# A change to a kernel

A Trainium2 kernel in Tile. Each change is traced through the code before it is run; then its result is given, and at the end why.

## The inputs

From the reference program:

~~~python
kernel_name = 'mk_gnn_resnorm_d2_gnn_r16_d9120f'
def setup_inputs(seed: int=0):
    np.random.seed(seed)
    _w = jnp.asarray
    def _rec_inputs():
        import jax
        import jax.numpy as jnp
        _gk = jax.random.key(seed)
        x = -0.0003713 + 1 * jax.random.normal(jax.random.fold_in(_gk, 1), (6250, 256), jnp.float32)
        src = jax.random.randint(jax.random.fold_in(_gk, 2), (100000,), 0, 6250, jnp.int32)
        dst = jnp.minimum((6250 * jax.random.uniform(jax.random.fold_in(_gk, 3), (100000,)) ** 2.0).astype(jnp.int32), 99999)
        _o = jnp.argsort(dst, stable=True)
        src = src[_o]
        dst = dst[_o]
        edge_type_8 = jax.random.randint(jax.random.fold_in(_gk, 12), (100000,), 0, 8, jnp.int32)
        return (x, src, dst, edge_type_8)
    x, src, dst, edge_type_8 = _rec_inputs()
    def _L0_gnn_setup():
        import jax, jax.numpy as jnp
        import numpy as np
        N, E, D, R, L = (3125, 15625, 256, 8, 3)
        key = jax.random.key(seed)
        k = jax.random.split(key, 7)
        scale = 1.0 / np.sqrt(D)
        x = jax.random.normal(k[0], (N, D), dtype=jnp.float32)
        edge_index = jax.random.randint(k[1], (2, E), 0, N, dtype=jnp.int64)
        edge_type = jax.random.randint(k[2], (E,), 0, R, dtype=jnp.int64)
        W_rel = jax.random.normal(k[3], (L, R, D, D), dtype=jnp.float32) * scale
        W_root = jax.random.normal(k[4], (L, D, D), dtype=jnp.float32) * scale
        bias = jax.random.normal(k[5], (L, D), dtype=jnp.float32) * 0.02
        return {'x': x, 'edge_index': edge_index, 'edge_type': edge_type, 'W_rel': W_rel, 'W_root': W_root, 'bias': bias}
    _L0_gnn_all = _L0_gnn_setup()
    _L0_gnn_in = {k: v for k, v in _L0_gnn_all.items() if k in ('W_rel', 'W_root', 'bias')}
    del _L0_gnn_all
    def _L1_gnn_setup():
        import jax, jax.numpy as jnp
        import numpy as np
        N, IN_CH, HEADS, OUT_CH, E = (3125, 256, 4, 64, 50000)
        key = jax.random.key(seed)
        k1, k2, k3, k4, k5 = jax.random.split(key, 5)
        x = jax.random.normal(k1, (N, IN_CH), dtype=jnp.float32)
        edge_index = jax.random.randint(k2, (2, E), 0, N, dtype=jnp.int64)
        bw = float(np.sqrt(6.0 / (IN_CH + HEADS * OUT_CH)))
        ba = float(np.sqrt(6.0 / (HEADS + OUT_CH)))
        weight = jax.random.uniform(k3, (IN_CH, HEADS * OUT_CH), jnp.float32, -bw, bw)
        attn_l = jax.random.uniform(k4, (HEADS, OUT_CH), jnp.float32, -ba, ba)
        attn_r = jax.random.uniform(k5, (HEADS, OUT_CH), jnp.float32, -ba, ba)
        return {'x': x, 'edge_index': edge_index, 'weight': weight, 'attn_l': attn_l, 'attn_r': attn_r}
    _L1_gnn_all = _L1_gnn_setup()
    _L1_gnn_in = {k: v for k, v in _L1_gnn_all.items() if k in ('weight', 'attn_l', 'attn_r')}
    del _L1_gnn_all
    return {'x': x, 'src': src, 'dst': dst, 'edge_type_8': edge_type_8, 'L0_gnn_W_rel': _L0_gnn_in['W_rel'], 'L0_gnn_W_root': _L0_gnn_in['W_root'], 'L0_gnn_bias': _L0_gnn_in['bias'], 'L1_gnn_weight': _L1_gnn_in['weight'], 'L1_gnn_attn_l': _L1_gnn_in['attn_l'], 'L1_gnn_attn_r': _L1_gnn_in['attn_r']}
~~~

## The kernel

This version passes the check below. Parts that the changes do not touch are left out, as marked.

~~~python
import math
from contextlib import ExitStack
import concourse.bass as bass
import concourse.tile as tile
from concourse import bass_isa, mybir
from concourse.bass import ds
from concourse.masks import make_identity
from concourse._compat import with_exitstack
F32 = mybir.dt.float32
I32 = mybir.dt.int32
BF16 = mybir.dt.bfloat16
AF = mybir.ActivationFunctionType
ALU = mybir.AluOpType
AX = mybir.AxisListType
PSUM = bass.MemoryType.PSUM
DRAM = bass.MemoryType.DRAM
DVE = mybir.EngineType.DVE
P = 128
EPS = 1e-5
GT = 4
# ... lines 21 to 35 stand in the diff
LEAD = 6
GWIN = 256
# ... lines 38 to 44 stand in the diff
        self.CH = (self.T + P - 1) // P
        self.W = []
        for c in range(self.CH * P // WB):
            f = min(1.0, (c + 1) * WB * P / E)
            step = 2.0 * N * f / E
# ... lines 50 to 61 stand in the diff
        return self.reach(range(self.TH, tm)) & self.reach(range(tm, self.T))
    def order(self):
        g = [list(range(k, min(k + GT, self.T))) for k in range(self.TH, self.T, GT)][::-1]
        a = [[t for t in k if t >= self.TM] for k in g if k[-1] >= self.TM]
        b = [[t for t in k if t < self.TM] for k in g if k[0] < self.TM]
        n = max(1, len(b) - LEAD)
        seq, k = [], 0
        for i, g in enumerate(b):
            while k < len(a) and k * n <= i * len(a):
                seq.append((0, a[k]))
                k += 1
            seq.append((1, g))
        return seq + [(0, g) for g in a[k:]]
    def hot_high(self, t):
        return self.N * ((P * (t + 1) + NEAR) / self.E) ** 2
    def hot_low(self, t):
        return self.N * (max(0, P * t - NEAR) / self.E) ** 2 - 1.0
    def hot_tiles(self, n):
        return [t for t in range(self.TH)
                if self.hot_low(t) - 0.01 <= n <= self.hot_high(t) + 0.01]
    def high(self, t):
        return max(self.N * ((P * (t + 1) + MARGIN) / self.E) ** 2, 127.0)
    def low(self, t):
        return self.N * (max(0.0, P * t - MARGIN) / self.E) ** 2 - 1.0
# ... lines 86 to 99 left out
    bias: bass.AP,
    weight: bass.AP,
    attn_l: bass.AP,
    attn_r: bass.AP,
    out: bass.AP,
):
    nc = tc.nc
    N, D = x.shape
    E = src.shape[0]
# ... lines 109 to 115 stand in the diff
    const = ctx.enter_context(tc.tile_pool(name="const", bufs=1))
    dram = ctx.enter_context(tc.tile_pool(name="dram", bufs=1, space=DRAM))
    xs = [x] + [dram.tile([N, D], F32, name=f"x{l}") for l in range(1, L)]
    xb = [None] + [dram.tile([N, 3 * D // 2], F32, name=f"xb{l}") for l in range(1, L)]
    flag = const.tile([1, 1], I32, name="flag")
    fast(tc, const, pl, x, xs, xb, src, dst, edge_type, w_rel, w_root, bias, weight,
         attn_l, attn_r, out, flag)
    bad = nc.values_load(flag[0:1, 0:1], min_val=0, max_val=6 * T + P)
    with tc.If(bad > 0):
        general(tc, x, src, dst, edge_type, w_rel, w_root, bias, weight, attn_l, attn_r, out)
def fast(tc, const, pl, x, xs, xb, src, dst, edge_type, w_rel, w_root, bias, weight,
         attn_l, attn_r, out, flag):
    nc = tc.nc
    N, D = x.shape
    E = src.shape[0]
    L, R = w_rel.shape[0], w_rel.shape[1]
    H, DH = attn_l.shape
    KC = D // P
    NT, T, CH, WMAX = pl.NT, pl.T, pl.CH, pl.WMAX
    KR = KC * R
    with ExitStack() as top:
        tab = top.enter_context(tc.tile_pool(name="tab", bufs=1))
        ident = tab.tile([P, P], F32, name="ident")
        idx = tab.tile([P, CH * P], I32, name="idx")
        key = tab.tile([P, CH * P], F32, name="key")
        pos = tab.tile([1, CH * P], I32, name="pos")
        iota_p = tab.tile([P, 1], F32, name="iota_p")
        eps = tab.tile([P, 1], F32, name="eps")
        bias_b = tab.tile([P, L, D], F32, name="bias_b")
        w1x = tab.tile([P, KC, D + 2 * H], F32, name="w1x")
        altab = tab.tile([P, NT, H], F32, name="altab")
        al3 = tab.tile([P, 3, NT, H], BF16, name="al3")
        ga = tab.tile([P, NT, H], F32, name="ga")
# ... lines 149 to 155 stand in the diff
        hl = tab.tile([P, pl.TH], F32, name="hl")
        dram = top.enter_context(tc.tile_pool(name="lanes", bufs=1, space=DRAM))
        lane = dram.tile([NT * P], I32, name="lane")
        with tc.tile_pool(name="ps_p", bufs=2, space=PSUM) as ps_p:
            tables(tc, pl, ps_p, src, dst, edge_type, ident, idx, key, pos, iota, iota_p,
                   lane, hk, hl, hif, dt, flag, R, H)
        y = dram.tile([NT * P, D], F32, name="y")
        with ExitStack() as s:
            wp = s.enter_context(tc.tile_pool(name="wp", bufs=1))
            sp = s.enter_context(tc.tile_pool(name="sp", bufs=1))
            xp = s.enter_context(tc.tile_pool(name="xp", bufs=3))
            ps_w = s.enter_context(tc.tile_pool(name="ps_w", bufs=4, space=PSUM))
            ps_d = s.enter_context(tc.tile_pool(name="ps_d", bufs=2, space=PSUM))
            ps_t = s.enter_context(tc.tile_pool(name="ps_t", bufs=1, space=PSUM))
            S = [sp.tile([P, KR, n * P + PAD], F32, name=f"S{f}") for f, n in enumerate(NS)]
            hold = {j: sp.tile([P, D], F32, name=f"hold{j}") for j in sorted(pl.shared(pl.TM))}
            nc.vector.memset(eps, EPS)
            for t in S:
                nc.scalar.memzero(t)
            nc.sync.dma_start(bias_b, bias.rearrange("l d -> (l d)").partition_broadcast(P))
            with tc.tile_pool(name="fold", bufs=2) as fp:
                fold_weights(tc, fp, w1x, weight, attn_l, attn_r)
            def load_w(l):
                q = nc.sync if l else nc.scalar
                wr = wp.tile([P, KC, R, D], F32, name="wr")
                wo = wp.tile([P, KC, D], F32, name="wo")
                for k in range(KC):
                    q.dma_start(
# ... lines 184 to 194 stand in the diff
                    with ExitStack() as u:
# ... lines 196 to 203 stand in the diff
        with tc.manual_schedule():
            attention(tc, pl, opn, A, al3, ga, hif, dt, yT0, iota, ident, eps, w1x, altab, y, out, H)
def tables(tc, pl, ps_t, src, dst, edge_type, ident, idx, key, pos, iota, iota_p, lane, hk, hl,
           hif, dt, flag, R, H):
    nc = tc.nc
    E, NT, T, CH, WMAX = pl.E, pl.NT, pl.T, pl.CH, pl.WMAX
    TF = E // P
    with tc.tile_pool(name="prep", bufs=1) as prep:
        make_identity(nc, ident)
        row = prep.tile([P, iota.shape[1]], F32, name="row")
        nc.gpsimd.iota(row, pattern=[[1, iota.shape[1]]], base=0, channel_multiplier=0,
                       allow_small_or_imprecise_dtypes=True)
        nc.gpsimd.iota(iota_p, pattern=[[0, 1]], base=0, channel_multiplier=1,
                       allow_small_or_imprecise_dtypes=True)
        tn = prep.tile([P, CH], F32, name="tn")
        nc.gpsimd.iota(tn, pattern=[[P, CH]], base=0, channel_multiplier=1,
                       allow_small_or_imprecise_dtypes=True)
        nc.scalar.copy(iota, row)
        raw, flt = [], []
        for i, (a, eng) in enumerate(((src, nc.sync), (dst, nc.scalar), (edge_type, nc.sync))):
# ... lines 224 to 229 left out
            if TF < T:
                eng.dma_start(r[n:n + 1, CH - 1], a[E - P:E].unsqueeze(0))
# ... lines 232 to 236 left out
            raw.append(r)
            flt.append(prep.tile([P, CH, P], F32, name=f"flt{i}"))
        sf, df, tf = flt
        parts = [(max(0, CH - 2), CH)]
        while parts[-1][0]:
            parts.append((max(0, parts[-1][0] - 4), parts[-1][0]))
        def turned(o, f, c0, c1):
            pt = ps_t.tile([P, 4 * P], F32, name="pt")
            for c in range(c0, c1):
                nc.tensor.transpose(pt[:, (c - c0) * P:(c - c0 + 1) * P], f[:, c], ident)
            nc.vector.tensor_copy(o[:, c0 * P:c1 * P], pt[:, :(c1 - c0) * P])
        for c0, c1 in parts:
            nc.vector.tensor_copy(sf[:, c0:c1], raw[0][:, c0:c1])
            turned(idx, sf, c0, c1)
        wm = prep.tile([P, CH], F32, name="wm")
        for b, w in enumerate(pl.W):
# ... lines 253 to 256 left out
        lim = float(pl.N) / float(E) ** 2
# ... lines 258 to 261 left out
        nc.vector.tensor_tensor(most, most, wm, ALU.subtract)
# ... lines 263 to 272 left out
        at = prep.tile([P, CH], F32, name="at")
# ... lines 274 to 279 left out
        def place(o, c0, c1):
            m0, m1 = pl.TM // P, (pl.TM + P - 1) // P
# ... lines 282 to 285 left out
            if m0 < m1 and c0 <= m0 < c1:
# ... lines 287 to 289 left out
                nc.vector.tensor_scalar(m, tn[:, m0:m1], float(pl.TM) - 0.5, None, op0=ALU.is_gt)
                nc.vector.tensor_tensor(up, up, o[:, m0:m1], ALU.subtract)
                nc.vector.scalar_tensor_tensor(o[:, m0:m1], up, m, o[:, m0:m1],
                                               op0=ALU.mult, op1=ALU.add)
        for c0, c1 in parts:
            nc.vector.tensor_copy(df[:, c0:c1], raw[1][:, c0:c1])
            nc.scalar.copy(tf[:, c0:c1], raw[2][:, c0:c1])
            nc.vector.tensor_reduce(lo[:, c0:c1], df[:, c0:c1], AX.X, ALU.min)
            nc.vector.tensor_tensor(
                sf[:, c0:c1], df[:, c0:c1],
                lo[:, c0:c1].unsqueeze(2).to_broadcast([P, c1 - c0, P]), ALU.subtract)
# ... lines 301 to 303 left out
            turned(key, sf, c0, c1)
# ... lines 305 to 308 left out
            for c in range(c0, c1):
                nc.tensor.matmul(pr[0:1, (c - c0) * P:(c - c0 + 1) * P], posf[:, c:c + 1], ident,
                                 start=True, stop=True)
            nc.vector.tensor_copy(pos[0:1, c0 * P:c1 * P], pr[0:1, :(c1 - c0) * P])
        ht = prep.tile([P, P], F32, name="ht")
        hi_i = prep.tile([P, pl.TH], I32, name="hi_i")
        nc.vector.scalar_tensor_tensor(ht, df[:, 0], 512.0, tf[:, 0], op0=ALU.mult, op1=ALU.add)
        ph = ps_t.tile([P, 4 * P], F32, name="pt")
        nc.tensor.transpose(ph[:, :P], ht, ident)
        nc.tensor.transpose(ph[:, P:2 * P], df[:, 0], ident)
        nc.vector.tensor_copy(dt, ph[:, P:P + NT])
        hn_i = prep.tile([P, NT], I32, name="hn_i")
        nc.vector.tensor_scalar(hn_i, idx[:, :NT], 7, None, op0=ALU.arith_shift_right)
        nc.vector.tensor_copy(hif, hn_i)
        nc.vector.tensor_scalar(hi_i, idx[:, :pl.TH], 7, None, op0=ALU.arith_shift_right)
        nc.vector.tensor_copy(hl, hi_i)
        nc.vector.scalar_tensor_tensor(hk, hl, float(R), ph[:, :pl.TH], op0=ALU.mult, op1=ALU.add)
        nc.vector.tensor_scalar(hi_i, idx[:, :pl.TH], P - 1, None, op0=ALU.bitwise_and)
        nc.vector.tensor_copy(hl, hi_i)
        if TF < T:
            nc.vector.memset(key[:P - (E - TF * P), T - 1:T], -1.0)
# ... lines 330 to 336 left out
        nc.vector.tensor_tensor(a, hi, lo, ALU.subtract)
# ... lines 338 to 356 left out
        nc.vector.tensor_scalar(b, tn, float(pl.TH) - 0.5, None, op0=ALU.is_lt)
# ... lines 358 to 368 left out
def fold_weights(tc, mp, w1x, weight, attn_l, attn_r):
    nc = tc.nc
    D = weight.shape[0]
    H, DH = attn_l.shape
    KC = D // P
    nc.sync.dma_start(w1x[:, :, :D], weight.rearrange("(k p) e -> p k e", p=P))
    for i, a in enumerate((attn_r, attn_l)):
        t = mp.tile([P, GT, D], F32, name="msg")
        ab, pr = t[:, 0], t[:, 1:1 + KC]
        nc.sync.dma_start(ab, a.rearrange("h d -> (h d)").partition_broadcast(P))
        nc.vector.tensor_tensor(pr, w1x[:, :, :D], ab.unsqueeze(1).to_broadcast([P, KC, D]),
                                ALU.mult)
# ... lines 381 to 387 stand in the diff
    KC = D // P
    R = wr.shape[2]
    NT = pl.NT
    LAST = N - (NT - 1) * P
    NG = len(groups)
    table = xs[l]
    done = ([], [])
    late = {j for f, j in ready if f == 0}
    def rows(j):
        return P if j < NT - 1 else LAST
    def onehot(i):
        g = groups[i][1]
        w = R * pl.W[g[0] // WB]
        oh = op.tile([P, GT, R * pl.WMAX], BF16 if l else F32, name="oh")
        nc.vector.tensor_tensor(
            oh[:, :len(g), :w], iota[:, :w].unsqueeze(1).to_broadcast([P, len(g), w]),
            key[:, g[0]:g[-1] + 1].unsqueeze(2).to_broadcast([P, len(g), w]), ALU.is_equal)
        return oh
    def places(i):
        f, g = groups[i]
        _, v = nc.values_load_multi_w_load_instructions(
            pos[0:1, g[0]:g[-1] + 1], engines=[DVE], min_val=0, max_val=NS[f] * P - 1,
            skip_runtime_bounds_check_because="a remainder of the ring's size")
        return v
    def gather(i):
        g = groups[i][1]
        msg = mp.tile([P, GT, 3 * D // 2 if l else D], F32, name="msg")
        for q, t in enumerate(g):
            nc.gpsimd.indirect_dma_start(
                out=msg[:, q, :], out_offset=None, in_=xb[l] if l else table,
                in_offset=bass.IndirectOffsetOnAxis(ap=idx[:, t:t + 1], axis=0))
        return msg
    def windows(i, msg, oh):
        g = groups[i][1]
        w = R * pl.W[g[0] // WB]
# ... lines 423 to 425 left out
        for n, (q, t) in enumerate(reversed(list(enumerate(g)))):
# ... lines 427 to 429 left out
            for k in range(KC):
                if l == 0:
                    nc.tensor.matmul(pw[:, k * w:(k + 1) * w], msg[:, q, k * P:(k + 1) * P],
                                     oh[:, q, :w], start=True, stop=True)
                    continue
# ... lines 435 to 439 left out
            res.append((q, t, pw))
        return res
    def add(i, wins, vals):
        f, g = groups[i]
        n = NS[f]
        W = pl.W[g[0] // WB]
        for q, t, pw in wins:
            a, b = pl.touched(t)
            o = S[f][:, :, ds(vals[q], W)]
            ins = nc.vector.tensor_tensor(
                o, o, pw.rearrange("p (a b) -> p a b", b=W), ALU.add)
            for j in done[f][-n:]:
                assert j > b
                if all((j - m) % n for m in range(a, b + 1)):
                    tc.declare_no_dep(ins.ins, group=f"used{l}_{f}_{j}",
                                      reason="the window lies in other node tiles of the ring")
            for h, j in ready:
                assert (h != f or j <= b or j in done[f]
                        or j % n not in [m % n for m in range(a, b + 1)])
    def load_rows(j):
        n = rows(j)
        t = xp.tile([P, D], F32, name="xin", bufs=3)
# ... lines 462 to 465 left out
    xres = {}
    def load_residual(j):
        n = rows(j)
        t = xres[j] = xp.tile([P, D], F32, name="xres", bufs=2)
# ... lines 470 to 472 left out
    def turn(t, xT=None):
        pt = ps_t.tile([P, 4 * P], F32, name="pt")
        for k in range(KC):
            nc.tensor.transpose(pt[:, k * P:(k + 1) * P], t[:, k * P:(k + 1) * P], ident)
        if xT is None:
            xT = xp.tile([P, KC, P], F32, name="xT", bufs=4)
        nc.scalar.copy(xT.rearrange("p k n -> p (k n)"), pt[:, :D])
        return xT
    def fold(f, j):
        n = NS[f]
        if j % n == 0 and j:
            nc.vector.tensor_tensor(S[f][:, :, :PAD], S[f][:, :, :PAD], S[f][:, :, n * P:],
                                    ALU.add)
            nc.vector.memset(S[f][:, :, n * P:], 0.0)
    def cols(f, j):
        at = (j % NS[f]) * P
        return S[f][:, :, at:at + P]
    def dense(f, j, xT):
        pd = ps_d.tile([P, 512], F32, name="pd")
        s = cols(f, j)
        for k in range(KC if xT is not None else 0):
            nc.tensor.matmul(pd[:, :D], xT[:, k], wo[:, k], start=(k == 0), stop=False)
            yield
        for k in range(KC):
            for r in range(R):
                i = nc.tensor.matmul(pd[:, :D], s[:, k * R + r], wr[:, k, r],
                                     start=(xT is None and k == r == 0), stop=(k == KC - 1 and r == R - 1))
                tc.add_to_no_dep_group(f"used{l}_{f}_{j}", i.ins)
                if k < KC - 1 or r < R - 1:
                    yield
        done[f].append(j)
        fin.append((f, j, pd))
# ... lines 505 to 510 stand in the diff
            nc.vector.tensor_copy(hold[j], pd[:, :D])
            return
        if j in hold:
            nc.vector.tensor_tensor(pd[:, :D], pd[:, :D], hold[j], ALU.add)
        nc.vector.tensor_tensor(pd[:, :D], pd[:, :D], bias_b[:, l], ALU.add)
        if not final:
            h = xp.tile([P, D], F32, name="h", bufs=2)
            nc.scalar.activation(h, pd[:, :D], AF.Relu)
# ... lines 519 to 531 stand in the diff
        st = xp.tile([P, 6], F32, name="st")
        mv = xp.tile([P, 2], F32, name="mv")
        rs = xp.tile([P, 1], F32, name="rs")
        nc.vector.bn_stats(st, z)
        nc.vector.bn_aggr(mv, st)
        nc.scalar.activation(rs, mv[:, 1:2], AF.Sqrt, bias=eps)
        nc.vector.reciprocal(rs, rs)
        yt = xp.tile([P, 3 * D // 2], F32, name="yt", bufs=2)[:, :D]
        nc.vector.tensor_scalar(yt, z, mv[:, 0:1], rs, op0=ALU.subtract, op1=ALU.mult)
        nc.sync.dma_start(y[j * P:(j + 1) * P, :], yt)
        return yt
    def logits(j, yt):
        if j == 0:
            turn(yt, yT0)
            return
        if prepared:
            opn.append(j)
        yT = turn(yt)
        pt = ps_t.tile([P, 4 * P], F32, name="pt")
        for k in range(KC):
            nc.tensor.matmul(pt[:, :H], yT[:, k], w1x[:, k, D + H:D + 2 * H],
                             start=(k == 0), stop=(k == KC - 1))
# ... lines 554 to 561 stand in the diff
                if t not in lows:
                    lows[t] = hp.tile([P, P], BF16, name="low", bufs=LOWS)
                    nc.vector.tensor_scalar(lows[t], iota[:, :P], hl[:, t:t + 1], None,
                                            op0=ALU.is_equal)
                    gone = list(lows)[:-LOWS]
                    assert not any(u in gone for _, u in pairs[m:] + [k[:2] for k in made])
                oh = hp.tile([P, NT * R], BF16, name="sel", bufs=SELS)
                nc.vector.tensor_scalar(oh, iota[:, :NT * R], float(512 * n), hk[:, t:t + 1],
                                        op0=ALU.add, op1=ALU.is_equal)
                made.append((n, t, oh))
            if m >= SELS - 2:
                n, t, oh = made.pop(0)
                tiles = pl.hot_tiles(n)
                if t == tiles[0]:
                    pc = ps_d.tile([P, 512], F32, name="pd")
                nc.tensor.matmul(pc[:, :NT * R], lows[t], oh, start=(t == tiles[0]),
                                 stop=(t == tiles[-1]))
                if t == tiles[-1]:
                    nc.scalar.copy(A[:, :, n * R:(n + 1) * R],
                                   pc[:, :NT * R].rearrange("p (j r) -> p j r", r=R))
                    nc.vector.tensor_reduce(top[:, n:n + 1], pc[:, :NT * R], AX.X, ALU.max)
            yield
        most = hp.tile([P, 2], F32, name="most")
        nc.vector.tensor_reduce(most[:, 0:1], top, AX.X, ALU.max)
        nc.vector.tensor_scalar(most[:, 0:1], most[:, 0:1], 256.5, None, op0=ALU.is_gt)
        nc.vector.memset(most[:, 1:2], 1.0)
        pt = ps_t.tile([P, 4 * P], F32, name="pt")
        nc.tensor.matmul(pt[0:1, 0:1], most[:, 0:1], most[:, 1:2], start=True, stop=True)
        nc.vector.tensor_copy(most[0:1, 0:1], flag)
        nc.vector.tensor_tensor(most[0:1, 0:1], most[0:1, 0:1], pt[0:1, 0:1], ALU.add)
        nc.vector.tensor_copy(flag, most[0:1, 0:1])
        yield
    def products():
        B = GT
        loads = [range(a, min(a + B, NT)) for a in range(0, NT, B)]
        def load(js):
            t = mp.tile([P, GT, 3 * D // 2 if l else D], F32, name="msg")[:, :, :D]
            full = len(js) if js[-1] < NT - 1 or LAST == P else len(js) - 1
            if full < len(js):
                nc.vector.memset(t[:, full], 0.0)
                nc.sync.dma_start(t[:LAST, full], table[(js[0] + full) * P:N, :])
            if full:
# ... lines 604 to 620 stand in the diff
                    nc.sync.dma_start(x3[:LAST, full], xb[l][(js[0] + full) * P:N, :])
                if full:
                    nc.sync.dma_start(x3[:, :full], xb[l][js[0] * P:(js[0] + full) * P, :].rearrange(
                        "(t p) d -> p t d", p=P))
                yield
# ... lines 626 to 640 stand in the diff
                                         stop=(j == js[-1] and c == 2))
            yield
            if m == 0:
                nc.vector.tensor_copy(sums, ph[:, :HH * D])
            else:
                nc.vector.tensor_tensor(sums, sums, ph[:, :HH * D], ALU.add)
        pt = ps_t.tile([P, 4 * P], F32, name="pt")
        for h in range(HH):
            for k in range(KC):
                nc.tensor.transpose(pt[:, (h * KC + k) * P:(h * KC + k + 1) * P],
                                    sums[:, h * D + k * P:h * D + (k + 1) * P], ident)
        for k in range(KC):
            for h in range(HH):
                o = cols(1, 0)[:, k * R:(k + 1) * R, h * HN:(h + 1) * HN]
                q = (h * KC + k) * P
                nc.vector.tensor_tensor(
                    o, o, pt[:, q:q + P].rearrange("p (n r) -> p r n", r=R), ALU.add)
        yield
    al3, ga, hif, yT0, lane, dst, iota_p = att
    prepared, opn = [], [0]
    def prepare():
        low, high = halves(A)
        prepared.append(True)
        split3(nc, xp, al3.rearrange("p c j h -> p c (j h)"), altab.rearrange("p j h -> p (j h)"))
# ... lines 665 to 667 left out
        for m in range(len(parts) + 2):
            todo = []
            if 0 <= m - 1 < len(parts):
                js = parts[m - 1]
                e = slice(js[0] * P, (js[-1] + 1) * P)
                t = ints.pop(m - 1)
                for k, o in enumerate((low, high)):
                    nc.vector.tensor_scalar(o[:, e], t[:, k * B * P:k * B * P + len(js) * P],
                                            iota_p, None, op0=ALU.is_equal)
            if m < len(parts):
                js = parts[m]
                t = hp.tile([P, GT, D], F32, name="ints")
                ints[m] = t.rearrange("p a d -> p (a d)").bitcast(I32)
                e = slice(js[0] * P, (js[-1] + 1) * P)
                for k, a in enumerate((lane, dst)):
                    nc.sync.dma_start(ints[m][:, k * B * P:k * B * P + len(js) * P],
                                      a[e].partition_broadcast(P))
            if m >= 2:
                js = parts[m - 2]
                t = hp.tile([P, GT, D], F32, name="picks").rearrange("p a d -> p (a d)")
                mask = t[:, :len(js) * NT].rearrange("p (a b) -> p a b", b=NT)
                nc.vector.tensor_tensor(
                    mask, iota[:, :NT].unsqueeze(1).to_broadcast([P, len(js), NT]),
                    hif[:, js[0]:js[-1] + 1].unsqueeze(2).to_broadcast([P, len(js), NT]),
                    ALU.is_equal)
                for j0 in range(js[0], js[-1] + 1, 2):
# ... lines 694 to 702 left out
                    todo.append((j0, n, pb))
            yield
# ... lines 705 to 712 left out
            yield
    last = {}
    for (f, j), i in ready.items():
        if f == 0 or j not in late:
            last[j] = (i, f)
    fetch = {}
    for j, (i, f) in last.items():
        fetch.setdefault(max(0, i - 5), []).append(j)
    early = {}
    for j, (i, f) in last.items():
        early.setdefault(max(0, i - 2), []).append(j)
# ... lines 724 to 730 stand in the diff
        nc.vector.memset(altab, 0.0)
    for i in range(NG + 5):
# ... lines 733 to 739 stand in the diff
        for j in sorted(fetch.get(i, []), reverse=True):
            held[j] = load_rows(j)
        if i < NG:
            msg = gather(i)
            vals = places(i)
        if i + AHEAD < NG:
            ohs.append(onehot(i + AHEAD))
        for j, yt in [t for k, t in log if k <= i - 2]:
            logits(j, yt)
        log = [(k, t) for k, t in log if k > i - 2]
        for f, j, pd in fin:
            yt = finish(f, j, pd)
            clear(f, j)
            if yt is not None:
                log.append((i, (j, yt)))
        fin.clear()
        if i < NG:
            wins = windows(i, msg, ohs.pop(0))
        n = PIECE * max(1, len(turned)) if i < NG else KC * (R + 1)
        while turned and n > 0:
            if next(turned[0], False) is False:
                turned.pop(0)
                break
# ... lines 763 to 768 stand in the diff
            xTs[j] = turn(held.pop(j))
        for f, j in sorted((k for k, r in ready.items() if r == i), key=lambda k: -k[1]):
            fold(f, j)
            kept = f == 1 and j in late
# ... lines 773 to 779 stand in the diff
    st = pool.tile([P, n, 6], F32, name=f"st_{tag}")
    mv = pool.tile([P, n, 2], F32, name=f"mv_{tag}")
    rs = pool.tile([P, n], F32, name=f"rs_{tag}")
    for t in range(n):
        nc.vector.bn_stats(st[:, t], z[:, t])
        nc.vector.bn_aggr(mv[:, t], st[:, t])
    nc.scalar.activation(rs, mv[:, :, 1], AF.Sqrt, bias=eps)
    nc.vector.reciprocal(rs, rs)
    for t in range(n):
        nc.vector.tensor_scalar(o[:, t], z[:, t], mv[:, t, 0:1], rs[:, t:t + 1],
                                op0=ALU.subtract, op1=ALU.mult)
def store(nc, out, o, j0, g):
    N = out.shape[0]
    NT = (N + P - 1) // P
    last = N - (NT - 1) * P
# ... lines 795 to 798 left out
    if full < g:
        nc.sync.dma_start(out[(j0 + full) * P:N, :], o[:last, full])
def softmax(nc, a, s, m, g, H):
    nc.vector.scalar_tensor_tensor(a, s, 0.01, s, op0=ALU.mult, op1=ALU.max)
    nc.vector.tensor_reduce(m, a, AX.X, ALU.max)
    nc.vector.tensor_tensor(a, a, m.unsqueeze(2).to_broadcast([P, g, H]), ALU.subtract)
# ... lines 805 to 808 left out
def halves(A):
    v = A.rearrange("p j s -> p (j s)")
    n = v.shape[1] // 2
    return v[:, :n], v[:, n:]
def split3(nc, pool, o, v):
    r = pool.tile(list(v.shape), F32, name="rest", bufs=1)
    nc.vector.tensor_copy(o[:, 0], v)
    nc.vector.tensor_tensor(r, v, o[:, 0], ALU.subtract)
    nc.vector.tensor_copy(o[:, 1], r)
    nc.vector.tensor_tensor(r, r, o[:, 1], ALU.subtract)
    nc.vector.tensor_copy(o[:, 2], r)
def attention(tc, pl, opn, A, al3, ga, hif, dt, yT0, iota, ident, eps, w1x, altab, y, out, H):
    nc = tc.nc
    NT = pl.NT
    D = y.shape[1]
    KC = D // P
    DH = D // H
    NL = len(opn)
    HD = H * DB
    assert HD == P
    G = min(7, 512 // ((NL + 1) * 3 * H))
    with ExitStack() as s:
        q1 = s.enter_context(tc.tile_pool(name="q1", bufs=1))
        q2 = s.enter_context(tc.tile_pool(name="q2", bufs=2))
# ... lines 833 to 836 left out
        low, high = halves(A)
        parts = [range(a, min(a + G, NT)) for a in range(0, NT, G)]
        parts = parts[1:-1] + parts[:1] + parts[-1:]
        def rows_of(js):
# ... lines 841 to 844 left out
        ygs = {c: rows_of(parts[c]) for c in range(3)}
        ohd = q1.tile([P, NT, DB], F32, name="ohd")
        nc.vector.tensor_tensor(ohd, iota[:, :DB].unsqueeze(1).to_broadcast([P, NT, DB]),
                                dt.unsqueeze(2).to_broadcast([P, NT, DB]), ALU.is_equal)
        mask = q1.tile([P, NT, NL], F32, name="mask")
        for n, j in enumerate(opn):
# ... lines 851 to 854 left out
        for k in range(KC):
            nc.scalar.copy(
# ... lines 857 to 863 left out
        assert opn[0] == 0
        for n, j in enumerate(opn[1:]):
# ... lines 866 to 877 left out
        nc.scalar.copy(xt, pz[:, :DH])
# ... lines 879 to 882 left out
        for js in parts:
            g, e = len(js), slice(js[0], js[-1] + 1)
            pg = ps_1.tile([P, 512], F32, name="p1")
            for u, t in enumerate(js):
# ... lines 887 to 907 left out
        for c, js in enumerate(parts):
# ... lines 909 to 912 left out
        def weighted(js):
            g = len(js)
            bt = q2.tile([P, G, P], F32, name="bt")
            for u0 in range(0, g, 4):
                n = min(4, g - u0)
                pb = ps_2.tile([P, 512], F32, name="p2")
                for u in range(n):
                    nc.tensor.transpose(pb[:, u * P:(u + 1) * P],
                                        bn[:, js[0] + u0 + u].rearrange("p h d -> p (h d)"), ident)
                nc.scalar.copy(bt[:, u0:u0 + n].rearrange("p n q -> p (n q)"), pb[:, :n * P])
# ... lines 923 to 963 left out
        pos = {0: weighted(parts[0])}
        prev = None
        for c in range(n + 1):
            if c + 1 < n:
                pos[c + 1] = weighted(parts[c + 1])
            if c < n:
                z = summed(parts[c], pos.pop(c), ygs.pop(c))
                if c + 3 < n:
                    ygs[c + 3] = rows_of(parts[c + 3])
# ... lines 973 to 980 left out
def general(tc, x, src, dst, edge_type, w_rel, w_root, bias, weight, attn_l, attn_r, out):
    nc = tc.nc
    N, D = x.shape
    E = src.shape[0]
    L, R = w_rel.shape[0], w_rel.shape[1]
    H, DH = attn_l.shape
    KC = D // P
    NT = (N + P - 1) // P
    NP = NT * P
    EB = P * GK
    NB = (E + EB - 1) // EB
    NFB = E // EB
    TP = (E - NFB * EB) // GK
    assert TP * GK == E - NFB * EB
    LAST = N - (NT - 1) * P
    AW = NP + GWIN
    TW = D + H
    CW = GCW
    with ExitStack() as ctx:
        const = ctx.enter_context(tc.tile_pool(name="gconst", bufs=1))
        dram = ctx.enter_context(tc.tile_pool(name="gdram", bufs=1, space=DRAM))
        ident = const.tile([P, P], F32, name="gident")
        make_identity(nc, ident)
        iota = const.tile([P, GWIN], F32, name="giota")
        nc.gpsimd.iota(iota, pattern=[[1, GWIN]], base=0, channel_multiplier=0,
# ... lines 1006 to 1008 left out
        bias_sb = const.tile([P, L, KC], F32, name="gbias")
        with nc.allow_non_contiguous_dma("768 biases"):
            nc.scalar.dma_start(bias_sb, bias.rearrange("l (k p) -> p l k", p=P))
        xr = dram.tile([N * R, D], F32, name="xr")
        tab = dram.tile([N, TW], F32, name="gtab")
        tab_l = dram.tile([N, H], F32, name="gtab_l")
# ... lines 1015 to 1017 left out
        def load_x(t, c0, nt):
            full = nt if c0 + nt < NT or LAST == P else nt - 1
            if full < nt:
                nc.vector.memset(t[:, full, :], 0.0)
                nc.sync.dma_start(t[:LAST, full, :], x[(c0 + full) * P:N, :])
# ... lines 1023 to 1026 left out
        with ExitStack() as s:
            idxp = s.enter_context(tc.tile_pool(name="gidxp", bufs=1))
            wp = s.enter_context(tc.tile_pool(name="gw", bufs=1))
            p2 = s.enter_context(tc.tile_pool(name="gp2", bufs=2))
            ps_t = s.enter_context(tc.tile_pool(name="gps_t", bufs=2, space=PSUM))
            ps_m = s.enter_context(tc.tile_pool(name="gps_m", bufs=3, space=PSUM))
            ps_w = s.enter_context(tc.tile_pool(name="gps_w", bufs=2, space=PSUM))
            idx = idxp.tile([P, NB, GK], I32, name="gidx_t")
# ... lines 1035 to 1044 left out
            with tc.tile_pool(name="gprep", bufs=1) as prep:
                ty = prep.tile([P, NB, GK], I32, name="gty")
                dsti = prep.tile([P, NB, GK], I32, name="gdsti")
                load_edges(idx, src, 0)
                load_edges(ty, edge_type, 0)
                load_edges(dsti, dst, -1)
                nc.vector.tensor_scalar(idx, idx, float(R), None, op0=ALU.mult)
                nc.vector.tensor_tensor(idx, idx, ty, ALU.add)
# ... lines 1053 to 1066 left out
                nc.vector.tensor_tensor(
                    rel, rel, mx[:, 0].unsqueeze(2).to_broadcast([P, NB, GK]), ALU.subtract)
                nc.vector.tensor_copy(lo_i, mx[:, 0])
                nc.vector.tensor_tensor(mm[:, 0], mx[:, 1], mx[:, 0], ALU.subtract)
# ... lines 1071 to 1074 left out
            def dense(l, wr, wo):
                for c in range((NP + CW - 1) // CW):
# ... lines 1077 to 1080 left out
                    if l == 0:
                        xin = p2.tile([P, CW // P, D], F32, name="gxin")
                        load_x(xin, n0 // P, nt)
                        for t in range(nt):
                            pt = ps_t.tile([P, KC, P], F32, name="gpt")
                            for k in range(KC):
                                nc.tensor.transpose(pt[:, k], xin[:, t, k * P:(k + 1) * P], ident)
                            nc.vector.tensor_copy(xT[:, :, t * P:(t + 1) * P], pt)
                    else:
                        for k in range(KC):
                            nc.scalar.activation(xT[:, k, :cw], agg[:, k, n0:n0 + cw], AF.Relu,
                                                 bias=bias_sb[:, l - 1, k:k + 1])
                    for o in range(KC):
                        pr = ps_m.tile([P, CW], F32, name="gpm")
                        for k in range(KC):
                            nc.tensor.matmul(pr[:, :cw], wo[:, k, o * P:(o + 1) * P],
                                             xT[:, k, :cw], start=(k == 0), stop=(k == KC - 1))
                        nc.vector.tensor_copy(agg[:, o, n0:n0 + cw], pr[:, :cw])
                    for t in range(nt):
                        j = n0 // P + t
                        rows = P if j < NT - 1 else LAST
                        st = p2.tile([P, R, D], F32, name="gst")
                        for q in range(R // 2):
                            pm = ps_m.tile([P, CW], F32, name="gpm")
                            for k in range(KC):
                                nc.tensor.matmul(pm, xT[:, k, t * P:(t + 1) * P],
                                                 wr[:, k, 2 * q:2 * q + 2, :],
# ... lines 1108 to 1110 left out
                        nc.sync.dma_start(
                            xr[j * P * R:(j * P + rows) * R, :].rearrange("(n r) d -> n r d", r=R),
                            st[:rows])
            def edges():
                with tc.For_i(0, NB) as b:
# ... lines 1116 to 1120 left out
                    nc.vector.tensor_copy(ib, idx[:, ds(b, 1), :].rearrange("p b k -> p (b k)"))
# ... lines 1122 to 1127 left out
                    with tc.For_i(0, more + 1) as i:
                        at = nc.s_assert_within(lo + i * GWIN, 0, NP - 1)
                        oh = p2.tile([P, GK, GWIN], F32, name="goh")
                        nc.vector.tensor_tensor(
                            oh, iota.unsqueeze(1).to_broadcast([P, GK, GWIN]),
# ... lines 1133 to 1141 left out
            for l in range(L):
                wr = wp.tile([P, KC, R, D], F32, name="gwr")
                wo = wp.tile([P, KC, D], F32, name="gwo")
                for k in range(KC):
                    nc.sync.dma_start(
                        wr[:, k], w_rel[l, :, k * P:(k + 1) * P, :].rearrange("r p e -> p r e"))
                    nc.sync.dma_start(wo[:, k], w_root[l, k * P:(k + 1) * P, :])
                dense(l, wr, wo)
                edges()
        hold = ctx.enter_context(tc.tile_pool(name="ghold", bufs=1))
        q1 = ctx.enter_context(tc.tile_pool(name="gq1", bufs=1))
        q2 = ctx.enter_context(tc.tile_pool(name="gq2", bufs=2))
        ps_a = ctx.enter_context(tc.tile_pool(name="gps_a", bufs=2, space=PSUM))
        w_sb = hold.tile([P, KC, D], F32, name="gw_sb")
        nc.sync.dma_start(w_sb, weight.rearrange("(k p) e -> p k e", p=P))
        attn = hold.tile([P, 2, D], F32, name="gattn")
        for i, a in enumerate((attn_l, attn_r)):
            nc.sync.dma_start(attn[:, i], a.rearrange("h d -> (h d)").partition_broadcast(P))
        y = hold.tile([P, NT, D], F32, name="gy")
        gidx = hold.tile([P, 2, NT], I32, name="ggidx")
        for i, a in enumerate((src, dst)):
# ... lines 1163 to 1167 left out
            nc.sync.dma_start(ei[NT - 1:NT, :LAST], a[(NT - 1) * P:N].unsqueeze(0))
            nc.vector.tensor_copy(ef, ei)
            pe = ps_a.tile([P, NT], F32, name="gpe")
            nc.tensor.transpose(pe, ef, ident[:NT, :NT])
            nc.vector.tensor_copy(gidx[:, i], pe)
        for j in range(NT):
            rows = P if j < NT - 1 else LAST
# ... lines 1175 to 1177 left out
            for k in range(KC):
                nc.scalar.activation(hT[:, k], agg[:, k, j * P:(j + 1) * P], AF.Relu,
                                     bias=bias_sb[:, L - 1, k:k + 1])
            z = q2.tile([P, 1, D], F32, name="gz")
            ph = ps_a.tile([P, KC, P], F32, name="gph")
            for k in range(KC):
                nc.tensor.transpose(ph[:, k], hT[:, k], ident)
            nc.vector.tensor_tensor(z[:, 0], xin[:, 0], ph.rearrange("p k d -> p (k d)"), ALU.add)
            layernorm(nc, q2, y[:, j:j + 1], z, 1, eps, "ga")
            py = ps_a.tile([P, KC, P], F32, name="gph")
            for k in range(KC):
                nc.tensor.transpose(py[:, k], y[:, j, k * P:(k + 1) * P], ident)
# ... lines 1190 to 1205 left out
        for j in range(NT):
# ... lines 1207 to 1219 left out
            pd = q2.tile([P, 1, H, DH], F32, name="gpd")
# ... lines 1221 to 1233 left out
def kernel(**inputs):
# ... lines 1235 to 1239 left out
    for name in _INS:
        a = _np.ascontiguousarray(inputs[name])
        arrays[f"in_{name}_dram"] = a
        args.append(nc.dram_tensor(f"in_{name}_dram", a.shape, mybir.dt.from_np(a.dtype),
                                   kind="ExternalInput").ap())
    shape = inputs["x"].shape
    args.append(nc.dram_tensor("out_0_dram", shape, F32, kind="ExternalOutput").ap())
# ... lines 1247 to 1250 left out
~~~

## The check

Each version is built for the chip and then run in the instruction-level simulator with its race detector on. The run must end, and the outputs must be finite and agree with the reference within bounds. A version can fail by a data race, a semaphore race, a deadlock, NaN or inf, wrong values, a read of memory that it has not written, or a refusal by the build. The simulator fills memory that was never written with NaN and refuses most reads of bytes that still belong to an earlier tile. Tile gives a tile its slot at its first write; tiles of one tag take their slots in the order in which the code first writes them, while other ready work may be reordered; a deadlock over slots is found when the kernel is built. The race detector takes semaphore waits and drains, with what follows from them, as order. Queue order serves between TensorE's matmuls and transposes, except in the row-tile case below; on another engine it does not order a compute instruction's write after an earlier compute instruction's read, whatever the distance. It also counts as data races, when nothing orders them, two engines on one PSUM bank and 32-partition quadrant, reads included; two matmuls from different row tiles of one tiling mode into one bank and quadrant; and two Pool instructions in which different Q7 cores both read or both write the same 16 partitions, the cores being counted from each operand's start partition. A wait on an engine's compute instruction covers its earlier compute instructions. Most reads of SBUF or PSUM bytes last written under another tensor's name are refused, padding included.

## Change 1, to the kernel above

~~~diff
--- before.py
+++ after.py
@@ -21,15 +21,15 @@
 NS = (4, 3)
 PAD = 32
 MARGIN = 800
-HOT = 32
+HOT = 16, 32
 SELS = 6
 LOWS = 15
-COUNT_AT = 8
-HOT_AT = 148, 130
+COUNT_AT = 46, 8
+HOT_AT = 130, 130
 NEAR = 450
 DB = 32
 PREP_AT = 164
-BUFS = 8, 8, 6
+BUFS = 8, 7, 6
 PIECE = 6
 WB = 32
 AHEAD = 4
@@ -38,7 +38,7 @@
 GK = 8
 GCW = 512
 class Plan:
-    def __init__(self, N, E, R):
+    def __init__(self, N, E, R, hot, TM=None):
         self.N, self.E = N, E
         self.NT = (N + P - 1) // P
         self.T = (E + P - 1) // P
@@ -50,12 +50,14 @@
             self.W.append(min(PAD, math.ceil(P * step + 5 * math.sqrt(P) * step + 2)))
         self.WMAX = max(self.W)
         self.TH = 0
-        while self.hot_high(self.TH) < HOT - 0.01:
+        while self.hot_high(self.TH) < hot - 0.01:
             self.TH += 1
         self.TH -= self.TH % GT
         mid = (self.T + self.TH) // 2
         self.TM = min(range(mid - 16, mid + 16),
                       key=lambda t: (len(self.shared(t)), abs(t - mid)))
+        if TM is not None:
+            self.TM = TM
     def reach(self, tiles):
         return {j for t in tiles for j in range(self.touched(t)[0], self.touched(t)[1] + 1)}
     def shared(self, tm):
@@ -109,7 +111,7 @@
     L, R = w_rel.shape[0], w_rel.shape[1]
     H, DH = attn_l.shape
     KC = D // P
-    pl = Plan(N, E, R)
+    pl = Plan(N, E, R, HOT[1])
     NT, T, CH, WMAX = pl.NT, pl.T, pl.CH, pl.WMAX
     LAST = N - (NT - 1) * P
     assert R * WMAX * KC <= 512 and E >= NT * P and NT <= P
@@ -149,7 +151,7 @@
         hif = tab.tile([P, NT], F32, name="hif")
         dt = tab.tile([P, NT], F32, name="dt")
         yT0 = tab.tile([P, KC, P], F32, name="yT0")
-        A = tab.tile([P, NT, HOT * R], BF16, name="A")
+        A = tab.tile([P, NT, HOT[1] * R], BF16, name="A")
         psi = top.enter_context(tc.tile_pool(name="psi", bufs=1, space=PSUM))
         iota = psi.tile([P, max(R * WMAX, NT * R)], F32, name="iota")
         hk = tab.tile([P, pl.TH], F32, name="hk")
@@ -184,11 +186,15 @@
                         wr[:, k], w_rel[l, :, k * P:(k + 1) * P, :].rearrange("r p e -> p r e"))
                     q.dma_start(wo[:, k], w_root[l, k * P:(k + 1) * P, :])
                 return wr, wo
-            groups = pl.order()
-            ready = {}
-            for i, (f, g) in enumerate(groups):
-                for j in pl.reach(g):
-                    ready[f, j] = i
+            first = Plan(N, E, R, HOT[0], pl.TM)
+            work = {}
+            for p in (first, pl):
+                groups = p.order()
+                ready = {}
+                for i, (f, g) in enumerate(groups):
+                    for j in p.reach(g):
+                        ready[f, j] = i
+                work[p] = groups, ready
             with tc.manual_schedule():
                 for l in range(L):
                     wr, wo = load_w(l)
@@ -196,8 +202,9 @@
                         op = u.enter_context(tc.tile_pool(name=f"op{l}", bufs=AHEAD + 2))
                         hp = u.enter_context(tc.tile_pool(name=f"hp{l}", bufs=1))
                         mp = u.enter_context(tc.tile_pool(name=f"mp{l}", bufs=BUFS[min(l, len(BUFS) - 1)]))
+                        p = pl if l else first
                         opn = layer(
-                            tc, pl, l, l == L - 1, groups, ready, S, hold, A, hk, hl, idx, key,
+                            tc, p, first, l, l == L - 1, *work[p], S, hold, A, hk, hl, idx, key,
                             pos, iota, ident, wr, wo, bias_b, x, xs, xb, eps, w1x, altab, y,
                             (al3, ga, hif, yT0, lane, dst, iota_p), flag,
                             mp, op, xp, hp, ps_w, ps_d, ps_t, H)
@@ -381,7 +388,7 @@
         for k in range(KC):
             nc.vector.tensor_reduce(w1x[:, k, D + i * H:D + (i + 1) * H],
                                     pr[:, k].rearrange("p (h d) -> p h d", h=H), AX.X, ALU.add)
-def layer(tc, pl, l, final, groups, ready, S, hold, A, hk, hl, idx, key, pos, iota, ident, wr, wo,
+def layer(tc, pl, first, l, final, groups, ready, S, hold, A, hk, hl, idx, key, pos, iota, ident, wr, wo,
           bias_b, x, xs, xb, eps, w1x, altab, y, att, flag, mp, op, xp, hp, ps_w, ps_d, ps_t, H):
     nc = tc.nc
     N, D = x.shape
@@ -505,6 +512,14 @@
     def clear(f, j):
         i = nc.scalar.memzero(cols(f, j))
         tc.add_to_no_dep_group(f"used{l}_{f}_{j}", i.ins)
+    splits = []
+    def split(j, pd, t, o):
+        r = xp.tile([P, D], F32, name="xres", bufs=2)
+        nc.vector.scalar_tensor_tensor(r, pd[:, :D], 0.0, o[:, 0], op0=ALU.max, op1=ALU.subtract)
+        nc.scalar.copy(o[:, 1], r)
+        yield
+        nc.vector.tensor_tensor(o[:, 2], r, o[:, 1], ALU.subtract)
+        nc.sync.dma_start(xb[l + 1][j * P:j * P + rows(j), :], t[:rows(j)])
     def finish(f, j, pd):
         n = rows(j)
         if f == 1 and j in late:
@@ -519,13 +534,8 @@
             nc.sync.dma_start(xs[l + 1][j * P:j * P + n, :], h[:n])
             t = xp.tile([P, 3 * D // 2], F32, name="yt", bufs=2)
             o = t.bitcast(BF16).rearrange("p (c d) -> p c d", c=3)
-            r = xp.tile([P, D], F32, name="rest", bufs=1)
-            nc.vector.tensor_scalar(o[:, 0], pd[:, :D], 0.0, None, op0=ALU.max)
-            nc.vector.scalar_tensor_tensor(r, pd[:, :D], 0.0, o[:, 0], op0=ALU.max,
-                                           op1=ALU.subtract)
-            nc.vector.tensor_copy(o[:, 1], r)
-            nc.vector.tensor_tensor(o[:, 2], r, o[:, 1], ALU.subtract)
-            nc.sync.dma_start(xb[l + 1][j * P:j * P + n, :], t[:n])
+            nc.scalar.activation(o[:, 0], pd[:, :D], AF.Relu)
+            splits.append(split(j, pd, t, o))
             return
         z = xp.tile([P, D], F32, name="h", bufs=2)
         nc.vector.scalar_tensor_tensor(z, pd[:, :D], 0.0, xres.pop(j), op0=ALU.max, op1=ALU.add)
@@ -554,8 +564,13 @@
         nc.vector.tensor_copy(altab[:, j], pt[:, :H])
     def count():
         lows, made, pc = {}, [], None
-        top = hp.tile([P, HOT], F32, name="top")
-        pairs = [(n, t) for n in range(HOT) for t in pl.hot_tiles(n)]
+        nodes = range(HOT[0])
+        if l:
+            nodes = [n for n in range(HOT[1])
+                     if n >= HOT[0] or pl.hot_tiles(n) != first.hot_tiles(n)]
+        top = hp.tile([P, HOT[1]], F32, name="top")
+        nc.vector.memset(top, 0.0)
+        pairs = [(n, t) for n in nodes for t in pl.hot_tiles(n)]
         for m in range(len(pairs) + SELS - 2):
             if m < len(pairs):
                 n, t = pairs[m]
@@ -604,17 +619,17 @@
                 nc.sync.dma_start(t[:, :full], table[js[0] * P:(js[0] + full) * P, :].rearrange(
                     "(t p) d -> p t d", p=P))
             return t
-        HH = HOT * R // P
-        HN = HOT // HH
+        HH = HOT[min(l, 1)] * R // P
+        HN = P // R
         sums = hp.tile([P, HH * D], F32, name="sums")
-        x3 = hp.tile([P, GT, 3 * D // 2], F32, name="x3")
+        x3 = hp.tile([P, GT, 3 * D // 2], F32, name="x3") if l else None
         rows_of, ph, m = {} if l else {0: load(loads[0])}, None, 0
         yield
         for m, js in enumerate(loads):
             g = len(js)
-            part = x3.rearrange("p a d -> p (a d)").bitcast(BF16).rearrange(
-                "p (a c d) -> p c a d", c=3, d=D)
             if l:
+                part = x3.rearrange("p a d -> p (a d)").bitcast(BF16).rearrange(
+                    "p (a c d) -> p c a d", c=3, d=D)
                 full = g if js[-1] < NT - 1 or LAST == P else g - 1
                 if full < g:
                     nc.vector.memset(x3[:, full], 0.0)
@@ -626,15 +641,17 @@
             else:
                 if m + 1 < len(loads):
                     rows_of[m + 1] = load(loads[m + 1])
-                t = rows_of.pop(m)[:, :g]
-                nc.scalar.copy(part[:, 0, :g], t)
-                nc.vector.tensor_tensor(t, t, part[:, 0, :g], ALU.subtract)
-                nc.scalar.copy(part[:, 1, :g], t)
+                t = rows_of.pop(m)
+                a = hp.tile([P, GT, P], F32, name="counts")
+                nc.scalar.copy(a[:, :g], A[:, js[0]:js[-1] + 1, :P])
                 yield
-                nc.vector.tensor_tensor(part[:, 2, :g], t, part[:, 1, :g], ALU.subtract)
             ph = ps_d.tile([P, 512], F32, name="pd")
             for h in range(HH):
                 for n, j in enumerate(js):
+                    if l == 0:
+                        nc.tensor.matmul(ph[:, :D], a[:, n], t[:, n], start=(n == 0),
+                                         stop=(j == js[-1]))
+                        continue
                     for c in range(3):
                         nc.tensor.matmul(ph[:, h * D:(h + 1) * D], A[:, j, h * P:(h + 1) * P],
                                          part[:, c, n], start=(n == c == 0),
@@ -724,7 +741,7 @@
     held, turned, xTs = {}, [], {}
     ohs = [onehot(i) for i in range(min(AHEAD, NG))]
     fin, log = [], []
-    counting = count() if l == 0 else iter(())
+    counting = count() if l < 2 else iter(())
     hot = products()
     prep = prepare() if final else iter(())
     if final:
@@ -733,7 +750,7 @@
         ahead = i >= PREP_AT and (i >= NG or groups[i][0] == 1)
         if ahead:
             next(prep, None)
-        for _ in range(2 if i >= COUNT_AT else 0):
+        for _ in range(2 if i >= COUNT_AT[min(l, 1)] else 0):
             next(counting, None)
         if i >= HOT_AT[min(l, 1)]:
             next(hot, None)
@@ -763,6 +780,8 @@
             n -= 1
         if i < NG:
             add(i, wins, vals)
+        for _ in range(1 if i < NG else 2):
+            splits[:] = [p for p in splits if next(p, False) is None]
         if ahead:
             next(prep, None)
         for j in sorted(early.get(i, []), reverse=True):
@@ -773,7 +792,7 @@
             if final and not kept:
                 load_residual(j)
             turned.append(dense(f, j, None if kept else xTs.pop(j)))
-    assert not (turned or fin or log or held or xTs)
+    assert not (splits or turned or fin or log or held or xTs)
     assert next(counting, None) is None and next(hot, 0) == 0 and next(prep, None) is None
     return sorted(opn)
 def layernorm(nc, pool, o, z, n, eps, tag):
~~~

### Trace

1. The hunks, in order.
- Constants: HOT becomes (16, 32), COUNT_AT (46, 8), HOT_AT (130, 130), BUFS (8, 7, 6).
- Plan takes `hot` and an optional TM. `first` is a second plan with hot=16 and the same TM. Layer 0 uses `first`; groups and ready are built per plan.
- `A` keeps its shape [128, 49, 256] bf16.
- New generator `split`: `r` under tag "xres" (bufs=2), ScalarE copy into `o[:, 1]`, deferred `o[:, 2]` and the xb store.
- `finish`: `o[:, 0]` is written by a ScalarE Relu from `pd`; tag "rest" is dropped here.
- `count`: nodes 0..15 in layer 0, the remaining nodes in layer 1, `top` memset.
- `products`: HH=1 in layer 0, no x3, fp32 tile "counts", fp32 matmul.
- Main loop: counting for l<2, splits advanced after `add`.

2. Plans. N=6250, E=100000, NT=49, T=782. hot_high(t)=6250*((128(t+1)+450)/1e5)^2.
- hot=32: the bound needs 128(t+1)+450 >= 7154, so t=52 and TH=52.
- hot=16: the bound is 5058.06; t=35 gives 5058, just under, so t=36 and TH=36.
- The largest node in tiles 0..35 is below 16, so it fits 16 nodes × 8 = 128 columns of `A`.
- `hk` and `hl` have 52 columns, and layer 0 reads t<36, in bounds.
- `pos` is placed by TM, which both plans share.
- `hold` is keyed by pl.shared(TM). The extra tiles 36..51 reach only low node tiles already in the reach of the lower range.

3. Are tiles 36..51 served by the window path in layer 0? `key` and `pos` are built for all CH*128 columns by `turned(key, ...)` and the `pos` copy. Tile 36 lies in block 36//32=1, as does tile 52, so W[1] applies to both. Step at tile 36 is smaller than at tile 63, so the span fits. The lines forming `key` and the flag checks are left out. A raised flag would only route to `general`.

4. Does layer 0's count finish before `products` reads A?
- NG in layer 0 is about (782-36)/4 = 187, plus a split at TM.
- Pairs for tiles 0..35: node n pairs with t when 128t <= 450+1265*sqrt(n+1) and 128(t+1)+450 >= 1265*sqrt(n).
- Counts per node: n=0, t 0..13 (14); n=1, 6..17 (12); n=2, 10..20 (11); n=3, 13..23 (11); n=4, 16..25 (10); n=5, 18..27 (10); n=6, 20..29 (10); n=7, 22..31 (10); n=8, 24..33 (10); n=9, 26..34 (9); n=10, 27..35 (9); n=11, 29..35 (7); n=12, 30..35 (6); n=13, 32..35 (4); n=14, 33..35 (3); n=15, 34..35 (2).
- The total is about 138, plus 4 tail steps = 142 steps. At two per trip from i=46 this ends near i=117, before 130.
- Every node 0..15 has a tile, so `A[:, :, :128]` is fully written before `nc.scalar.copy(a[:, :g], A[:, js..., :P])`.

5. Layer 1 recount. Node 10 reaches t <= (450+4195)/128 = 36, which differs from `first`, so nodes 10..31 are counted.
- About 9 tiles each, tapering near 51: roughly 170 pairs, 87 trips from i=8, ending near i=95, before 130.
- Columns 80..255 are written or rewritten, and 0..79 stay valid because the tile lists are equal.
- Each `pc` group opens with `start=(t == tiles[0])`. `top` is zeroed, so uncounted columns are defined.
- Layer 2 reads the A left by layer 1.

6. Layer 0 product. `matmul(ph[:, :D], a[:, n], t[:, n])` has both operands fp32 in SBUF and a 256-column output, within one bank. `start` is set on n==0 and `stop` on the last j. The last load has js=[48], g=1, with `t[:, full]` memset before the partial DMA. HN=128//8=16 equals the old 32//2. `sums` is [128,256], and the transposes fill 256 columns of `pt`.

7. Values in split. o0=bf16(relu), r=relu-o0, o1=bf16(r), o2=r-o1, the same arithmetic as before. The `scalar_tensor_tensor` has one PSUM input and one SBUF input, which is legal. ScalarE and VectorE both read `pd`; by the verdict's premise Tile orders same-bank pairs of two engines within a tensor. This code runs under `tc.manual_schedule()`, whose effect on that tracking is not printed; the unchanged Relu into `h` sits between VectorE accesses of the same `pd`.

8. Issue order within trip i: `finish` (Relu into h, Relu into o0), `clear`, `windows`, `dense` pieces, `add`, then the splits. The first `next` issues the stt and the ScalarE copy and yields None, so the entry is kept. In trip i+1 it issues o2 and the DMA, returns False and is dropped.
- The read of `pd` now comes after the dense pieces of the same trip. Tag "pd" has 2 slots, shared by dense, `pc` and `ph`.
- Does a new "pd" tile, first written between finish and split, need the held slot? The finished pd holds one slot until the stt. The dense of trip i takes the other, unless `pc` or `ph` holds it.
- `pc` lives across trips while counting, from its first tile to its last. With `pc` open, dense(next) waits for the finished pd's release, which is the stt on VectorE, behind `add`.
- `add` needs the `windows` matmuls, issued on TensorE before the dense pieces, so `add` runs, then the stt, then dense. ScalarE's o0 was issued earlier. No cycle arises.
- A dense ends with `break`, and its pd is finished in the next trip, so `fin` holds at most one entry per trip.
- If `pc` opens at the top of trip i+1, the split of trip i has already been issued.

9. Tags "yt" and "xres", two slots each. At most one finish per trip: t of trip i is released by the DMA of trip i+1, and t of trip i+1 is written before that into the second slot. t of trip i+2 follows the release. `r` of trip i is released by o2 in trip i+1, and list order runs the older generator first. `load_residual` uses "xres" only when final, where no split occurs; both shapes are [128,256] fp32.

10. Tail. For i>=NG there are two passes per trip, so a split begun in the last trip completes, satisfying the assert. The xb[l+1] stores all precede the next layer's gathers in trace order.

11. Space.
- Layer 0 drops x3 (6144 B) and gains counts (2048 B); xp drops "rest" only if `split3` does not keep it, and `split3` still uses that tag.
- Layer 1 drops one msg slot (6144 B) and gains "low" 15×256=3840 B, "sel" 6×784=4704 B, and top, net about +2.5 KiB.
- The full total cannot be formed from the printed lines. Layer 2 keeps six msg slots plus "ints" and "picks" (8 KiB), so layer 1 is comparable: 43008+8700 against 36864+8192, some 6.6 KiB above layer 2. This remains an open risk.
- `hold` is unchanged.

12. Weighing. No printed line gives a certain fault. The possible ones, in order met: SBUF overflow in layer 1, then a "pd" slot deadlock. The riskiest new access is the deferred read of `pd` in `split`; it is closed by `windows` being issued before the dense loop and the splits line following `add`. A pass is expected.

Verdict before the run: it passes the check (chance of passing: 72 in 100).

### Result

The version deadlocked.

~~~text
DeadlockException: Deadlock detected!
Tile pd_3400 (needed by I-3401, InstMatmult from kernel.py::501) is waiting for a slot of tag 'pd' (without tag= or offset=, a tile's tag is its name) of pool 'ps_d' (bufs=2); all of that tag's slots are held by pd_3276, pd_3352.
Tile msg_3884 (needed by I-3887, InstDMACopy from kernel.py::423) is waiting for a slot of tag 'msg' (without tag= or offset=, a tile's tag is its name) of pool 'mp0' (bufs=8); all of that tag's slots are held by msg_3425, msg_3483, msg_3543, msg_3604, msg_3660, msg_3718, msg_3779, msg_3831.
If the tiles on a line above must be live at the same time, raise bufs= for their tag or give some of them another tag.
  line 1266, in kernel: with tile.TileContext(nc) as tc:
~~~

## Trying a fix

In layer 0 `pd_3400` is the tile of a dense; line 501 is its first root matmul. By the numbering, `pd_3352` is likely `count`'s open `pc` and `pd_3276` the finished tile. Step 8 missed an edge. `add` writes a dynamic window of `S[f]`, so it must follow the dense matmuls already issued that read `S[f]`; `declare_no_dep` covers only tiles in `done`, never the one in progress. VectorE's `scalar_tensor_tensor`, the last reader of the finished tile, stands behind `add`. So dense waits for that read, the read for `add`, and `add` for dense. The `msg_3884` line is the gather running ahead of stalled windows. The change set this off by deferring that read into `split`. A repair must issue it before the next dense; `finish` does so also for `ph` and layer 1.

~~~diff
--- before.py
+++ after.py
@@ -514,7 +514,5 @@
         tc.add_to_no_dep_group(f"used{l}_{f}_{j}", i.ins)
     splits = []
-    def split(j, pd, t, o):
-        r = xp.tile([P, D], F32, name="xres", bufs=2)
-        nc.vector.scalar_tensor_tensor(r, pd[:, :D], 0.0, o[:, 0], op0=ALU.max, op1=ALU.subtract)
+    def split(j, r, t, o):
         nc.scalar.copy(o[:, 1], r)
         yield
@@ -536,5 +534,8 @@
             o = t.bitcast(BF16).rearrange("p (c d) -> p c d", c=3)
             nc.scalar.activation(o[:, 0], pd[:, :D], AF.Relu)
-            splits.append(split(j, pd, t, o))
+            r = xp.tile([P, D], F32, name="xres", bufs=2)
+            nc.vector.scalar_tensor_tensor(r, pd[:, :D], 0.0, o[:, 0], op0=ALU.max,
+                                           op1=ALU.subtract)
+            splits.append(split(j, r, t, o))
             return
         z = xp.tile([P, D], F32, name="h", bufs=2)
~~~

Every reader of a finished `pd` now precedes the next dense, so at most `pc` or `ph` holds the other slot. With one finish per trip, `xres` and `yt` need two slots: the tile of trip i is released by instructions issued in trip i+1, before trip i+2 asks. Values and space stay as they were. What remains is a fault the deadlock hid, such as layer 1's space or the recount, which the left-out lines do not exclude. Chance of passing: 80 in 100.

The patched version passed the check.

The run confirms that reading `pd` in `finish` ends the deadlock, and the space fault that the forecast feared did not show; the patched version was not run on a chip. The patch cures the fault and keeps the change: `split` still defers the ScalarE copy, `o[:, 2]` and the store. It gives up only the subtraction's place behind `add`. The try's sentence that a repair must issue the read before the next dense is too strict: it is enough that the read stands ahead of `add` on VectorE. The loop over `splits` could instead stand between `windows` and `add`, which no run shown here tries.

## Why change 1 failed

The deciding rule lies in this kernel: `add` writes `S[f][:, :, ds(vals[q], W)]` at a run-time offset and is exempted only `for j in done[f][-n:]`, so it waits for the reads of a dense still under way on the same `f`. The layers are traced under `tc.manual_schedule()`, which keeps VectorE's instructions in the order written, so nothing behind `add` can pass it. Before the change `finish` issued every read of `pd` ahead of the dense loop.

On a chip. The build stops while the instructions are being ordered, so no program exists and nothing reaches a chip.

The trace in hindsight. Step 8 set up the right case, `pc` open and dense waiting for the finished tile, then closed it wrongly: "`add` needs the `windows` matmuls, issued on TensorE before the dense pieces, so `add` runs, then the stt, then dense." It counted only what `add` reads from PSUM.

The missing edge is a write after a read in `S[f]`. `done[f].append(j)` comes after the last of the 2 + 16 = 18 matmuls of a dense with its own `xT`. With `PIECE = 6` and one dense waiting, its first trip already issues four reads of `s` behind the 2 root products, so `add` in that same trip must wait for them when its group lies on the same `f`.

Step 12 repeated the false closure, although it listed the "pd" slot deadlock and called the deferred read of `pd` the riskiest access. Its sentence "No printed line gives a certain fault" is false too, since the lines of `add`, `dense` and `split` that close the cycle are printed. The patched version has the same pools and slot counts and passes, so the SBUF overflow that step 12 listed first does not occur. The counts of steps 2 and 4 hold on recount. In step 11 the gap between layers 1 and 2 is 6652 bytes by its own figures, 6.5 KiB and not 6.6.

To carry over. When a change defers the last read of a tile in a tag with few slots, list every dependency, write-after-read included, of each instruction now queued ahead of that read on its engine. Check whether any of them waits on an instruction that needs a new slot of the same tag, or that is queued behind one that does, as the reads of `s` here stand behind the first root matmul.
